# A change to a kernel

A Trainium2 kernel in raw Bass. Each change is traced through the code before it is run; then its result is given, and at the end why.

## The inputs

From the reference program:

~~~python
kernel_name = 'mk_xattn_ffn_d4_seqx_r8_913e8e'
~~~

The reference program's inputs, by name, type and shape:

~~~text
x: float32 [8, 256, 128]
ctx_1024: float32 [8, 64, 128]
L0_xattn_Wq: float32 [128, 128]
L0_xattn_Wkv: float32 [128, 16]
L0_xattn_Wo: float32 [128, 128]
L0_ffn_norm_g: float32 [128]
L0_ffn_norm_b: float32 [128]
L0_ffn_slot_g: float32 [128]
L0_ffn_slot_b: float32 [128]
L0_ffn_scale: float32 [1]
L0_ffn_slot_embeds: float32 [16, 64, 128]
L0_ffn_Wg: float32 [16, 128, 256]
L0_ffn_bg: float32 [16, 256]
L0_ffn_Wu: float32 [16, 128, 256]
L0_ffn_bu: float32 [16, 256]
L0_ffn_Wd: float32 [16, 256, 128]
L0_ffn_bd: float32 [16, 128]
L1_xattn_w_sim: float32 [384]
L1_xattn_b_sim: float32 [1]
L1_xattn_W_qv: float32 [512, 128]
L1_xattn_b_qv: float32 [128]
L1_ffn_gate_w: float32 [64, 128]
L1_ffn_gate_bias: float32 [64]
L1_ffn_Wg: float32 [64, 88, 128]
L1_ffn_Wu: float32 [64, 88, 128]
L1_ffn_Wd: float32 [64, 128, 88]
L1_ffn_Sg: float32 [176, 128]
L1_ffn_Su: float32 [176, 128]
L1_ffn_Sd: float32 [128, 176]
L2_xattn_Wq_w: float32 [128, 128]
L2_xattn_Wq_b: float32 [128]
L2_xattn_Wk_w: float32 [128, 128]
L2_xattn_Wk_b: float32 [128]
L2_xattn_Wv_w: float32 [128, 128]
L2_xattn_Wv_b: float32 [128]
L2_ffn_router_w: float32 [8, 128]
L2_ffn_w1: float32 [128, 1536]
L2_ffn_w2: float32 [1536, 128]
L3_xattn_Wk: float32 [128, 128]
L3_xattn_Wv: float32 [128, 128]
L3_xattn_bv: float32 [128]
L3_xattn_Wq: float32 [128, 128]
L3_xattn_bq: float32 [128]
L3_xattn_Wo: float32 [128, 128]
L3_xattn_bo: float32 [128]
L3_ffn_w1: float32 [512, 128]
L3_ffn_conv_w: float32 [512, 1, 3]
L3_ffn_conv_b: float32 [512]
L3_ffn_w2: float32 [128, 512]
~~~

## The kernel

This version passes the check below. Parts that the changes do not touch are left out, as marked.

~~~python
from contextlib import ExitStack
import concourse.bass as bass
from concourse import mybir
ALU = mybir.AluOpType
ACT = mybir.ActivationFunctionType
AX = mybir.AxisListType
F32 = mybir.dt.float32
BF16 = mybir.dt.bfloat16
F32R = mybir.dt.float32r
P = 128
B, N, D = 8, 256, 128
C = 64
T = B * N
NT = T // P
TB = N // P
NG = NT // 4
# ... lines 17 to 20 left out
E1, I1 = 64, 88
NC1 = E1 * I1 // P
G1 = 8
RG = 4
# ... lines 25 to 40 left out
def build_program(nc, A, out):
    with ExitStack() as ctx:
        def sb(name, shape, dt=F32):
            return ctx.enter_context(nc.sbuf_tensor(name, shape, dt))
        def sem(name):
            return ctx.enter_context(nc.semaphore(name))
        psum = ctx.enter_context(nc.psum_tensor("psum", [P, 8, 512], F32))
# ... lines 48 to 51 left out
        ident = sb("ident", [P, P])
# ... lines 53 to 78 left out
        gw1 = sb("gw1", [P, E1])
        gbias = sb("gbias", [P, E1])
# ... lines 81 to 99 left out
        arena = sb("arena", [P, ARENA])
        with ExitStack() as first:
            egu = first.enter_context(nc.sbuf_tensor("egu", [P, 2, 2 * F0], F32))
            edn = first.enter_context(nc.sbuf_tensor("edn", [P, 2, F0], F32))
            tail = first.enter_context(nc.sbuf_tensor("tail", [P, TAIL], F32))
        w2r = sb("w2r", [P, 2, NC2, 2 * P], F32R)
        taken = [0]
        def carve(*shape, dt=F32):
            n = 1
            for k in shape:
                n *= k
            words = n if dt == F32 else (n + 1) // 2
            if taken[0] < ARENA < taken[0] + words:
                taken[0] = ARENA
            v = arena[:, taken[0]:taken[0] + words] if taken[0] < ARENA else tail[:, taken[0] - ARENA:taken[0] - ARENA + words]
            taken[0] += words
            assert taken[0] <= ARENA + TAIL, taken[0]
            if dt != F32:
                v = v.bitcast(dt)
            if len(shape) == 2:
                v = v.rearrange("p (a b) -> p a b", a=shape[0])
            elif len(shape) == 3:
                v = v.rearrange("p (a b c) -> p a b c", a=shape[0], b=shape[1])
            elif len(shape) == 4:
                v = v.rearrange("p (a b c d) -> p a b c d", a=shape[0], b=shape[1], c=shape[2])
            return v
# ... lines 126 to 144 left out
        taken[0] = 0
        PT = carve(NC0, T)
        eo_from = taken[0]
        slotsT = carve(E0, B, S0)
        taken[0] = eo_from
        eo = carve(NC0, B, D + 1)
        rinvA = carve(NT)
        at_experts = taken[0]
# ... lines 153 to 157 left out
        taken[0] = at_experts
# ... lines 159 to 164 left out
        taken[0] = at_experts + B * 2 * S0
# ... lines 166 to 168 left out
        taken[0] = 0
# ... lines 170 to 186 left out
        in_routing = taken[0]
        taken[0] = 0
        rwb = carve(RG, T)
        silS = carve(2 * NG, 512)
        taken[0] = max(taken[0], in_routing)
        sc1 = carve(NT, E1)
        sfc = carve(NT, E1)
        t1 = carve(NT, E1)
        t2 = carve(NT, E1)
        t3 = carve(NT, E1)
        gs = carve(NT, G1)
        gkeep = carve(NT, G1)
# ... lines 199 to 212 stand in the diff
        v2 = carve(B, D)
        s2 = carve(NT, C)
        e2 = carve(NT, C)
# ... lines 216 to 219 left out
        taken[0] = 0
# ... lines 221 to 231 left out
        taken[0] = 0
# ... lines 233 to 236 left out
        taken[0] = max(taken[0], 9776)
# ... lines 238 to 244 left out
        taken[0] = 24096
        sel2 = carve(2, P, dt=BF16)
        w2q = carve(NC3, D, dt=BF16)
        taken[0] = 8192
        convB = carve(3, HID3)
        taken[0] = 10464
        w3f = carve(3, HID3)
        taken[0] = 19432
        conv_bias = carve(HID3)
        taken[0] = 12000
# ... lines 255 to 278 left out
        wgu_lo = sem("wgu_lo")
        wdn_hi = sem("wdn_hi")
# ... lines 281 to 287 stand in the diff
        ranking = sem("ranking")
        sgu_halves = sem("sgu_halves")
# ... lines 290 to 355 left out
        qv_ready = sem("qv_ready")
        rl_mm = sem("rl_mm")
# ... lines 358 to 369 stand in the diff
        gate_ready = sem("gate_ready")
        up_ready = sem("up_ready")
# ... lines 372 to 404 left out
        gi_sb = sem("gi_sb")
        l2_ready = sem("l2_ready")
# ... lines 407 to 412 stand in the diff
            return (L == 0 and g > 0) or (L == 1 and g < NG - 1) or (L == 5 and g < 1) or (L in (4, 6) and g in (1, 3))
        STATS_BY_POOL = ((1, 0), (1, 1))
# ... lines 415 to 433 left out
        def sgu(half, w, c=None):
            at = slice(SH1 * I1 * w, SH1 * I1 * (w + 1)) if c is None else slice(SH1 * I1 * w + I1 * c, SH1 * I1 * w + I1 * (c + 1))
# ... lines 436 to 446 left out
        def twice(ap):
            return ap.rearrange("p (b j) -> p b j", j=C).unsqueeze(2).broadcast_to([P, ap.shape[1] // C, 2, C])
# ... lines 449 to 467 left out
        def _(sp):
            xt = A["x"].rearrange("(t p) d -> p t d", p=P)
            sp.dma_start(X[:, 0:4, :], xt[:, 0:4, :]).then_inc(x_in[0], 16)
            for dst, src in ((ctxT[:, :], A["ctxT"]), (wk0[:, :], A["wk0"])):
                sp.dma_start(dst, src).then_inc(w_k0, 16)
            sp.dma_start(wq0[:, :], A["wq0"]).then_inc(w_l0, 16)
            sp.dma_start(X[:, 4:8, :], xt[:, 4:8, :]).then_inc(x_in[1], 16)
            for dst, src in ((ctxTd, A["ctxTd"]), (wv0[:, :], A["wv0"])):
                sp.dma_start(dst, src).then_inc(w_l0, 16)
            for g in range(2, NG):
                sp.dma_start(X[:, 4 * g:4 * g + 4, :], xt[:, 4 * g:4 * g + 4, :]).then_inc(x_in[g], 16)
            for dst, src in ((slot_raw, A["slots"].rearrange("(t p) d -> p t d", p=P)), (cols[:, 0:NCOL], A["cols"]),
                             (scal[:, :], A["scal"].partition_broadcast(P)), (wo0[:, :], A["wo0"]), (ebias[:, :, :], A["ebias"]),
                             (rows[:, :, :], A["rows"].partition_broadcast(P))):
                sp.dma_start(dst, src).then_inc(w_slots, 16)
            for k in range(2):
                sp.dma_start(egu[:, k, :], A["egu"][k, :, :]).then_inc(egu_in[k], 16)
                sp.dma_start(edn[:, k, :], A["edn"][k, :, :]).then_inc(edn_in[k], 16)
            sp.dma_start(gbias[:, :], A["gbias"].partition_broadcast(P)).then_inc(w_rest, 16)
            for dst, name in ((wqv, "wqv"), (gw1, "gw1"), (sgT, "sgT"), (suT, "suT"), (sdT, "sdT"), (wq2, "wq2"), (wk2, "wk2"),
                              (wv2, "wv2"), (rw2, "rw2"), (wq3, "wq3"), (wk3, "wk3"), (wv3, "wv3"), (wo3, "wo3")):
                whole = dst[:, :, :] if len(A[name].shape) == 3 else dst[:, :]
                sp.dma_start(whole, A[name]).then_inc(w_rest, 16)
            def load_egu(e, k, free):
                sp.wait_ge(wgu_lo, free)
                sp.dma_start(egu[:, k, :], A["egu"][bass.ds(e, 1), :, :].rearrange("a p n -> (a p) n")).then_inc(egu_in[k], 16)
            def load_edn(e, k, free):
                sp.wait_ge(ed_ready, free)
                sp.dma_start(edn[:, k, :], A["edn"][bass.ds(e, 1), :, :].rearrange("a p n -> (a p) n")).then_inc(edn_in[k], 16)
# ... lines 497 to 499 left out
            sp.wait_ge(eg_ready, 1)
            sp.dma_start(w1f, A["w1f"]).then_inc(w_rest, 16)
            sp.dma_start(w2f, A["w2f"]).then_inc(w_rest, 16)
            with sp.Fori(1, E0 // 2 - 1) as i:
# ... lines 504 to 508 left out
            sp.wait_ge(x_done, 2 * NT)
            sp.dma_start(ctx_tok, A["ctx"].rearrange("(q p) d -> p q d", p=P)).then_inc(ctx_in, 16)
            def load_gu(c, k, free):
                sp.wait_ge(wgu_lo, free + STEPS0)
                sp.dma_start(w1gu(k), A["w1"][bass.ds(c, 1), :, 0:2 * P].rearrange("a p n -> (a p) n")).then_inc(egu_in[k], 16)
            def load_dn(c, k, free):
                sp.wait_ge(wdn_lo, free)
                sp.dma_start(w1dn(k), A["w1"][bass.ds(c, 1), :, 2 * P:3 * P].rearrange("a p n -> (a p) n")).then_inc(edn_in[k], 16)
            for k in range(2):
                load_gu(k, k, 0)
                load_dn(k, k, 0)
            def load_pair(i):
                for k in range(2):
                    load_gu(i * 2 + (k + 2), k, i * 2 + (k + 1))
                    load_dn(i * 2 + (k + 2), k, i * 2 + (k + 1))
# ... lines 524 to 535 stand in the diff
            with sp.Fori(1, NC1 // 2 - 1) as i:
                load_pair(i)
            sp.dma_start(w2all, A["w2"]).then_inc(w2_in, 16)
            sp.wait_ge(ctx_in, 16)
            sp.dma_start(ctx_twice.rearrange("p b j -> p (b j)"), A["ctxTd"]).then_inc(ctx_in, 16)
            ot = out.rearrange("(t p) d -> p t d", p=P)
            parts = ((0, 4), (4, 8), (8, 12), (12, 14), (14, 15), (15, 16))
            for a, b in parts:
                sp.wait_ge(x_done, 7 * NT + b)
                sp.dma_start(ot[:, a:b, :], X[:, a:b, :]).then_inc(out_done, 16)
            sp.wait_ge(out_done, 16 * len(parts))
        @block.gpsimd
        def _(pool):
            step = [0]
            def then(ins):
                step[0] += 1
                ins.then_inc(pool_step, 1)
                pool.wait_ge(pool_step, step[0])
# ... lines 554 to 557 left out
            then(pool.memset(ident[:, :], 0.0))
            pool.affine_select(out=ident[:, :], in_=ident[:, :], compare_op=ALU.not_equal, fill=1.0, base=0,
# ... lines 560 to 575 left out
            pool.tensor_copy(identb[:, :], ident[:, :])
            def ln_power(L, g):
                s = slice(4 * g, 4 * g + 4)
                if L in LAST_ALONE and g == NG - 1:
                    three = slice(NT - 4, NT - 1)
                    s = slice(NT - 1, NT)
# ... lines 582 to 586 left out
                if applied_by_act(L, g):
                    pool.tensor_tensor(stats[:, s, 0], wide(zero[:, :], 4), mv[:, s, 0], ALU.subtract)
# ... lines 589 to 595 left out
                if applied_behind(L, g):
# ... lines 597 to 601 left out
                    then(pool.tensor_tensor(xn[:, s, :], X[:, s, :], wide(mv[:, s, 0:1], 4, D), ALU.subtract))
                    pool.tensor_tensor(xn[:, s, :], xn[:, s, :], wide(rstd[:, s].unsqueeze(2), 4, D), ALU.mult).then_inc(ln_xn, 1)
# ... lines 604 to 606 left out
            def experts0_low():
                gate_up0_low(0, 0, 0)
                def shifted(b, j):
# ... lines 610 to 612 left out
                    pool.tensor_tensor(part, part, wide(shift_row(b).unsqueeze(1), 2, N), ALU.subtract).then_inc(pt_shifted, 1)
                def expert_pair(i, last=False):
                    for k in range(2):
                        for f in range(2):
# ... lines 617 to 619 left out
                            if later(i, 1):
# ... lines 621 to 637 left out
            def experts1_low():
                for m in range(2 * NG):
                    pool.wait_ge(sil_s, m + 1)
                    if m in (0, 3):
                        pool.wait_ge(ranking, 1 + m // 3)
# ... lines 643 to 660 stand in the diff
                        weights = not (last and ahead == RG)
                        if s % 4 == 1 and weights and (later(j, 1) or s > 1):
# ... lines 663 to 670 stand in the diff
                with pool.Fori(1, NC1 // RG - 1) as j:
                    chunk_group(j)
                chunk_group(NC1 // RG - 1, True)
# ... lines 674 to 677 left out
            def w2_low(part):
                c = slice(NC2 // 2 * part, NC2 // 2 * (part + 1))
# ... lines 680 to 684 left out
            def quantised_norm():
                def scaled(g):
                    s = slice(4 * g, 4 * g + 4)
                    pool.wait_ge(qi_done, 2 * g + 1)
                    pool.tensor_tensor(qa[:, s, :], xn[:, s, :], wide(qs3[:, s].unsqueeze(2), 4, D), ALU.mult).then_inc(ln_rstd, 1)
                for g in range(NG):
                    s = slice(4 * g, 4 * g + 4)
# ... lines 692 to 694 left out
                    then(pool.tensor_tensor(xn[:, s, :], X[:, s, :], wide(mv[:, s, 0:1], 4, D), ALU.subtract))
                    pool.tensor_tensor(xn[:, s, :], xn[:, s, :], wide(rstd[:, s].unsqueeze(2), 4, D), ALU.mult).then_inc(ln_xn, 1)
                    scaled(g)
            for L in range(LAYERS):
                if L == 7:
# ... lines 700 to 703 left out
                    pool.memset(share.bitcast(F32), 1.0 / C).then_inc(pool_made, 1)
                    quantised_norm()
                    continue
                if L == 0:
                    def keys(b):
                        pool.tensor_tensor(kbd[:, b], wide(krep[:, b * C:(b + 1) * C].unsqueeze(1), H0 // 2, C),
                                           wide(rowmask[:, :].unsqueeze(2), H0 // 2, C), ALU.mult).then_inc(kbd_done[1], 1)
# ... lines 711 to 728 left out
                    def token_norm(g):
                        s, half, sq = slice(4 * g, 4 * g + 4), slot_half[:, 0:4, :], slot_sq[:, 0:4, :]
# ... lines 731 to 734 left out
                        then(pool.tensor_tensor(xn[:, s, :], X[:, s, :], wide(mv[:, s, 0:1], 4, D), ALU.subtract))
# ... lines 736 to 740 left out
                        pool.tensor_tensor(xn[:, s, :], xn[:, s, :], wide(rstd[:, s].unsqueeze(2), 4, D), ALU.mult).then_inc(ln_xn, 1)
# ... lines 742 to 745 left out
                    then(pool.tensor_tensor(slot_n, slot_raw, wide(srstd[:, 2, :].unsqueeze(2), ES // P, D), ALU.subtract))
# ... lines 747 to 750 left out
                    pool.tensor_tensor(slot_n, slot_n, wide(srstd[:, 1, :].unsqueeze(2), ES // P, D), ALU.mult).then_inc(se_n, 1)
# ... lines 752 to 757 left out
                if L == 1:
                    for k in range(4 * B):
                        pool.wait_ge(brec_done, k + 1)
                        pool.tensor_tensor(qb[:, k % 4], qb[:, k % 4], wide(recB[:, k % 4].unsqueeze(2), 2, N), ALU.mult)\
# ... lines 762 to 766 left out
                    pool.memset(eo[:, :, :, D:D + 1], 1.0).then_inc(pool_made, 1)
                if L == 2:
                    pool.wait_ge(ln_xn, NG * 2 + NG)
                    pool.wait_ge(bt_norm, 1)
                    pool.tensor_tensor(X[:, :, :], X[:, :, :], wide(rows[:, ROW["qv1_b"], :].unsqueeze(1), NT, D), ALU.add)\
# ... lines 772 to 779 left out
                if L == 4:
# ... lines 781 to 788 left out
                    last.then_inc(pool_made, 1)
                    w2_low(0)
                if L == 5:
                    pool.wait_ge(ln_xn, NG * 5 + NG)
                    for g in range(NG):
                        r = slice(512 * g, 512 * g + 512)
                        pool.wait_ge(xh_hi, E0 + NG + g + 1)
                        pool.tensor_tensor(norm_half(g, 1), xnT[:, r], norm_half(g, 0).bitcast(F32), ALU.subtract).then_inc(xh_lo, 1)
                    pool.wait_ge(rw_done, NG + 1)
# ... lines 798 to 804 left out
        def _(act):
            def copy(dst, src):
                return act.activation(dst, src, ACT.Copy)
# ... lines 808 to 934 left out
            def expert_pair(i, last=False):
                for k in range(2):
                    for f in range(2):
                        n = i * 4 + (2 * k + f)
                        if f == 0:
                            if later(n, 1):
                                gate_up0_high(n + 1, i, k, 1)
                        elif k == 0:
                            gate_up0_high(n + 1, i, 1, 0)
                        elif not last:
# ... lines 945 to 948 left out
                        if f == 0 and later(i, 1):
                            eo_evac(i * 2 + (k - 2), k, i - 1 if k == 0 and later(i, 2) else None)
                        if f == 0 and k == 0 and later(i, 2):
# ... lines 952 to 999 left out
            def gate_up1_high(c, slot, loaded):
                act.wait_ge(egu_in[slot], loaded)
                if later(c, 2):
                    act.wait_ge(up_ready, c * NG - NG)
                copy(wgu[:, slot, 0, :], w1gu(slot)).then_inc(wgu_hi, 1)
            def down1_high(c, slot, loaded):
                act.wait_ge(edn_in[slot], loaded)
                if later(c, 2):
# ... lines 1008 to 1011 left out
            def routed1(hf):
                act.wait_ge(rl_mm, hf + 1)
                act.activation(sc1[:, 8 * hf:8 * hf + 8, :], bank(hf).rearrange("p (t e) -> p t e", e=E1), ACT.Sigmoid).then_inc(rl_sig, 1)
# ... lines 1015 to 1021 left out
            for g in range(NG):
                r = slice(512 * g, 512 * g + 512)
# ... lines 1024 to 1031 left out
            def silu1(n, k):
                act.wait_ge(gate_ready, n + 1)
                if later(n, 2):
                    act.wait_ge(prod_done, n - 1)
                act.activation(sil[:, k, :], bank(k), ACT.Silu).then_inc(nl_done, 1)
            def hidden1_high(n, s):
                act.wait_ge(hid_done, n + 1)
                if later(n, 4):
                    act.wait_ge(down_done, n - 3)
                copy(hh[:, s % 4, 0, :], h1[:, s % 2, :]).then_inc(hh_hi, 1)
            for m in range(2 * NG):
                act.wait_ge(sg_ready, m + 1)
                act.activation(silS[0:I1, m, :], psum[0:I1, 3 + m % 2, :], ACT.Silu)
                copy(uS[0:I1, m, :], psum[0:I1, 5 + m % 2, :]).then_inc(sil_s, 1)
                if m == 5:
                    gate_up1_high(1, 1, 8 * E0 + 16)
            silu1(0, 0)
            silu1(1, 1)
# ... lines 1050 to 1058 stand in the diff
            row_copy(0, 1)
            row_copy(0, 3)
            hidden1_high(0, 0)
            def chunk_group1(j, last=False):
                for s in range(4 * RG):
                    if later(j, 1) or s >= 2:
                        silu1(j * (4 * RG) + s, s % 2)
                    ahead = s // 4 + 1
                    weights = not (last and ahead == RG)
                    if not later(j, 1) and s == 2:
                        row_copy(1, 1)
                    if later(j, 1) or s > 1:
# ... lines 1071 to 1076 stand in the diff
                        down1_high(j * RG + ahead, ahead % 2, j * (8 * RG) + (8 * E0 + 16 * (ahead // 2) + 16))
            chunk_group1(0)
            with act.Fori(1, NC1 // RG - 1) as j:
                chunk_group1(j)
            chunk_group1(NC1 // RG - 1, True)
# ... lines 1082 to 1095 left out
            def w2_high(part):
                c = slice(NC2 // 4 * part, NC2 // 4 * (part + 1))
# ... lines 1098 to 1134 left out
            def tokens5(g):
                r = slice(512 * g, 512 * g + 512)
# ... lines 1137 to 1155 left out
            def hidden2_high(n):
                act.wait_ge(hid_done, DONE1 + n + 1)
                if n >= 4:
# ... lines 1159 to 1167 stand in the diff
            for q in range(NG):
                row2(NG + q)
                hidden2_high(q)
# ... lines 1171 to 1219 left out
            def integers_in(u):
                q, ks = STEPS3[u]
                c = slice(NC3 * ks[0], NC3 * (ks[-1] + 1))
# ... lines 1223 to 1266 left out
        def _(dve):
            step = [0]
            def then(ins):
                step[0] += 1
                ins.then_inc(dve_step, 1)
                dve.wait_ge(dve_step, step[0])
            def ln_stats(L, g):
# ... lines 1274 to 1287 left out
                s = slice(4 * g, 4 * g + 4)
# ... lines 1289 to 1348 left out
            def token_scales(g):
# ... lines 1350 to 1353 left out
                dve.reciprocal(qs3[:, r], rs3[:, r]).then_inc(qi_done, 1)
# ... lines 1355 to 1367 left out
            dve.tensor_tensor(kbd[:, 0], wide(krep[:, 0:C].unsqueeze(1), H0 // 2, C),
                              wide(rowmask[:, :].unsqueeze(2), H0 // 2, C), ALU.mult).then_inc(kbd_done[0], 1)
# ... lines 1370 to 1380 left out
            for t in range(NT + 3):
                if t < NT:
# ... lines 1383 to 1387 left out
                    dve.tensor_tensor(simS[:, t % 2], sim, wide(mx0[:, t % 2, :].unsqueeze(2), H0, C), ALU.subtract).then_inc(sim_used, 1)
# ... lines 1389 to 1403 left out
            def brec(k):
# ... lines 1405 to 1407 left out
                dve.reciprocal(recB[:, k % 4, :], sumB[:, k % 4, :]).then_inc(brec_done, 1)
# ... lines 1409 to 1451 left out
            def expert_pair(i, last=False):
                for k in range(2):
                    for f in range(2):
# ... lines 1455 to 1462 left out
                        if f == 0 and k == 0 and later(i, 2):
# ... lines 1464 to 1481 left out
            def weight_scales():
                dve.wait_ge(wsum_mm, 1)
                then(dve.tensor_scalar(wm, psum[:, 1, 0:2], 1.0 / (D * HID3), 1e-5, ALU.mult, ALU.max))
                dve.reciprocal(wr, wm).then_inc(wq_done, 1)
            def integer_weights(part):
# ... lines 1487 to 1490 left out
                elif part < 4:
                    dve.wait_ge(wq_done, k + 2)
                    dve.tensor_scalar(both[k], both[k], MAGIC + 1.0, MAGIC - 1.0, ALU.min, ALU.max).then_inc(wq_done, 1)
                elif part == 4:
# ... lines 1495 to 1503 left out
            for t in range(NT):
# ... lines 1505 to 1507 left out
                then(dve.reciprocal(rinvA[:, t:t + 1], psum[:, 2 + t % 4, D:D + 1]))
# ... lines 1509 to 1517 left out
            for hf in range(2):
                r = slice(8 * hf, 8 * hf + 8)
# ... lines 1520 to 1524 left out
                dve.tensor_tensor(s1[:, r, :], sim, wide(mx1[:, r].unsqueeze(2), 8, C), ALU.subtract).then_inc(sim_sub, 1)
            for hf in range(2):
                r = slice(8 * hf, 8 * hf + 8)
                dve.wait_ge(sim_exp, hf + 1)
                then(dve.tensor_reduce(den1[:, r], e1[:, r, :], AX.X, ALU.add))
                then(dve.reciprocal(rden1[:, r], den1[:, r]))
                dve.tensor_tensor(e1n[:, r, :], e1[:, r, :], wide(rden1[:, r].unsqueeze(2), 8, C), ALU.mult).then_inc(e1_norm, 1)
# ... lines 1532 to 1535 left out
            then(dve.reciprocal(bsm[0:B, 2:3], bsm[0:B, 1:2]))
# ... lines 1537 to 1553 left out
            def routing():
                for hf in range(2):
                    r = slice(8 * hf, 8 * hf + 8)
                    dve.wait_ge(rl_sig, hf + 1)
                    last = dve.tensor_tensor(sfc[:, r, :], sc1[:, r, :], wide(gbias[:, :].unsqueeze(1), 8, E1), ALU.add)
# ... lines 1559 to 1562 left out
                tmp = t3.rearrange("p t (g j) -> p (t g) j", j=8)
# ... lines 1564 to 1566 left out
                for k in (2, 1):
                    x0, x1, y = slice(at, at + k), slice(at + k, at + 2 * k), slice(at + 2 * k, at + 3 * k)
# ... lines 1569 to 1582 left out
                dve.scalar_tensor_tensor(t1.rearrange("p t (g j) -> p (t g) j", j=8),
                                         wide(gkeep.rearrange("p t g -> p (t g)").unsqueeze(2), NT * G1, 8), -3.0e38,
# ... lines 1585 to 1589 left out
                for t in range(NT):
                    last = dve.match_replace(t2[:, t, :], top8[:, t, :], t1[:, t, :], -3.0e38)
                then(last)
# ... lines 1593 to 1602 stand in the diff
            def row_copy(e, q):
                dve.wait_ge(rb_mm, e * NG + q + 1)
                dve.tensor_copy(rwb[:, e, 512 * q:512 * q + 512], bank(4 + q)).then_inc(rb_sb[1], 1)
            def hidden1(n, s):
                k, own = s % 2, slice(512 * (s % 4), 512 * (s % 4) + 512)
# ... lines 1608 to 1611 left out
                if later(n, 2):
                    dve.wait_ge(hh_hi, n - 1)
                    dve.wait_ge(hh_lo, n - 1)
                dve.tensor_tensor(h1[:, k, :], bank(2 + k), rwb[:, s // 4, own], ALU.mult).then_inc(hid_done, 1)
            for s in range(4 * RG):
# ... lines 1617 to 1628 stand in the diff
            with dve.Fori(1, NC1 // RG - 1) as j:
                for s in range(4 * RG):
                    hidden1(j * (4 * RG) + s, s)
            for s in range(4 * RG):
                hidden1(UNITS1 - 4 * RG + s, s)
# ... lines 1634 to 1636 left out
            def softmax(n, hf):
                r = slice(8 * hf, 8 * hf + 8)
# ... lines 1639 to 1641 left out
                dve.tensor_tensor(s2[:, r, :], sim, wide(mx2[:, r].unsqueeze(2), 8, C), ALU.subtract).then_inc(sim_sub, 1)
            def denominators(n, hf):
                r = slice(8 * hf, 8 * hf + 8)
                dve.wait_ge(sim_exp, 2 * n + hf + 3)
                then(dve.tensor_reduce(den2[:, r], e2[:, r, :], AX.X, ALU.add))
                then(dve.reciprocal(rden2[:, r], den2[:, r]))
# ... lines 1648 to 1661 left out
            def two_best(hf):
                ts, r = range(8 * hf, 8 * hf + 8), slice(8 * hf, 8 * hf + 8)
# ... lines 1664 to 1676 left out
            then(dve.reciprocal(rs2[:, 1, :], rs2[:, 0, :]))
            then(dve.tensor_tensor(cw2, rest2, pr2, ALU.mult))
            then(dve.tensor_tensor(cw2, cw2, wide(rs2[:, 1, :].unsqueeze(2), NT, E2), ALU.mult))
            then(dve.tensor_copy(cpk[:, :, 0:E2], cw2))
            then(dve.tensor_tensor(cw2, cw2, cpk[:, :, 0:E2], ALU.subtract))
# ... lines 1682 to 1699 stand in the diff
                dve.scalar_tensor_tensor(v2w[:, n % 3, :], bank(q), 0.0, cB[:, 0 if n < 4 * NG else 1, 512 * q:512 * q + 512], ALU.max, ALU.mult)\
                    .then_inc(prod_done, 1)
            def hidden2(n):
# ... lines 1703 to 1734 left out
            def quant_scale(u):
                q, ks = STEPS3[u]
                r = slice(2 * q + ks[0], 2 * q + ks[-1] + 1)
# ... lines 1738 to 1740 left out
                dve.reciprocal(qs4[:, r], am4[:, r]).then_inc(qs4_done, 1)
# ... lines 1742 to 1785 left out
        def _(pe):
# ... lines 1787 to 1792 left out
            def busy(k, n):
                for _ in range(n):
                    mm(psum[:, k, 0:P], ident[:, :], ident[:, :])
            def ln_transpose(L, g):
# ... lines 1797 to 1808 left out
                for j in range(4):
                    last = pe.transpose(psum[:, into, P * j:P * j + P], xn[:, 4 * g + j, :], ident[:, :])
# ... lines 1811 to 1814 left out
            def token_rows(g):
                pe.wait_ge(ln_xn, g + 1)
                for j in range(4):
                    last = pe.transpose(psum[:, 4, P * j:P * j + P], xn[:, 4 * g + j, :], ident[:, :])
# ... lines 1819 to 2027 left out
            pe.wait_ge(pool_made, 1)
# ... lines 2029 to 2052 left out
            def sim_T(q):
                pe.wait_ge(simT_sb, q + 2)
                for a in range(TB):
                    last = pe.transpose(psum[:, 2 + q // 2, 256 * (q % 2) + P * a:256 * (q % 2) + P * a + P],
                                        simT[:, q, P * a:P * a + P], ident[:, :])
# ... lines 2058 to 2071 left out
            for a in range(TB):
                last = pe.transpose(psum[0:B, 7, P * a:P * a + P], mx1b[:, B * a:B * a + B], ident[:, :])
            last.then_inc(bt_tp, 1)
            for u in range(NT // 2):
# ... lines 2076 to 2078 left out
                last = pe.transpose(psum[:, 4 + u // 4, P * (u % 4):P * (u % 4) + P],
                                    e1n[:, 2 * u:2 * u + 2, :].rearrange("p r j -> p (r j)"), ident[:, :])
# ... lines 2081 to 2083 left out
            for a in range(TB):
                last = pe.transpose(psum[:, 7, 256 + B * a:256 + B * a + B], btn[0:B, P * a:P * a + P], ident[0:B, 0:B])
            last.then_inc(bt_tp, 1)
            def attended(b):
                q, r = b // 2, b % 2
                pe.wait_ge(aT_sb, q // 2 + 1)
                own = slice(C * r, C * r + C)
# ... lines 2091 to 2109 left out
            def routing_logits(g):
                pe.wait_ge(ln_xnT, 3 * NG + g + 1)
                for t in range(4 * g, 4 * g + 4):
                    last = mm(psum[:, t // 8, E1 * (t % 8):E1 * (t % 8) + E1], xnT[:, P * t:P * t + P], gw1[:, :])
# ... lines 2114 to 2152 left out
            def gate_up1(n, s, slot):
                q, k = s % 4, s % 2
                if later(n, 2):
                    pe.wait_ge(nl_done, n - 1)
                product(bank(k), lambda h: wgu[:, slot, h, 0:P], lambda h: norm_half(q, h)).then_inc(gate_ready, 1)
                if later(n, 2):
# ... lines 2159 to 2166 left out
            def shared_down(g):
                pe.wait_ge(hs_done, 2 * g + 2)
                if g:
                    pe.wait_ge(sil_s, 2 * NG if g > 1 else 2 * NG - 1)
                for j in range(4):
                    for c in range(SH1):
                        last = mm(psum[:, SD_BANKS[g], P * j:P * j + P], uS[0:I1, 2 * g + c, P * j:P * j + P], sdT[:, c, :], c == 0, c == SH1 - 1)
                last.then_inc(sd_ready, 1)
# ... lines 2175 to 2191 stand in the diff
                    slot = s // 4 % 2
                    if s % 4 == 0:
                        pe.wait_ge(wgu_lo, j * RG + (s // 4 + 1) + STEPS0)
                    if first and s == 1:
                        pe.wait_ge(sil_s, 2 * NG - 1)
                    if not first or s:
                        gate_up1(j * (4 * RG) + s, s, slot)
                    if first and s < 3:
                        if s == 1:
                            for g in range(NG):
                                shared_down(g)
# ... lines 2203 to 2215 stand in the diff
            pe.wait_ge(rl_sig, 2)
            pe.wait_ge(wgu_lo, 1 + STEPS0)
            gate_up1(0, 0, 0)
# ... lines 2219 to 2221 left out
            with pe.Fori(1, NC1 // RG - 1) as j:
                chunk_group1(j)
            chunk_group1(NC1 // RG - 1, False, True)
            def outputs1_T(g):
# ... lines 2226 to 2230 left out
                for j in range(4):
                    last = pe.transpose(psum[:, g, P * j:P * j + P], oT[:, 512 * g + P * j:512 * g + P * j + P], ident[:, :])
# ... lines 2233 to 2245 left out
            def values_row(into, row):
                mm(bank(into).rearrange("p (b d) -> p b d", d=D), ones[0:1, :],
                   rows[0:1, ROW[row], :].unsqueeze(1).broadcast_to([1, B // 2, D]), True, False)
# ... lines 2249 to 2256 left out
            def pairs_T(n, hf):
                pe.wait_ge(sim_exp, 2 * n + hf + 3)
                for b in range(4 * hf, 4 * hf + 4):
                    last = pe.transpose(psum[:, PAIRS_T[n] + hf, P * (b % 4):P * (b % 4) + P],
                                        e2[:, TB * b:TB * b + TB, :].rearrange("p r j -> p (r j)"), ident[:, :])
                last.then_inc(e2_tp, 1)
            def attend(n, L, t, vals):
                b, own = t // TB, slice(C * (t % TB), C * (t % TB) + C)
# ... lines 2265 to 2335 left out
                    pe.wait_ge(v2_sb, 3)
                product(bank(q), lambda h: w2part(h, c, 0), lambda h: norm_half(q, h)).then_inc(up_ready, 1)
# ... lines 2338 to 2344 stand in the diff
                pe.wait_ge(hh_lo, DONE1 + n + 1)
                mm(bank(4 + q), w2part(0, c, 1), hh[:, n % 4, 1, :], False, c == NC2 - 1).then_inc(down_done, 1)
            def combine_rows2():
                pe.wait_ge(rw_done, NG + 1)
                for q in range(2):
                    half = bank(4 + 3 * q).bitcast(BF16)
                    for j in range(8):
# ... lines 2352 to 2364 stand in the diff
                for j in range(4):
                    last = pe.transpose(psum[:, g, P * j:P * j + P], o2T[:, 512 * g + P * j:512 * g + P * j + P], ident[:, :])
# ... lines 2367 to 2399 left out
            def tokens_T(g):
# ... lines 2401 to 2405 left out
                for j in range(4):
                    last = pe.transpose(psum[:, 2 + g % 2, P * j:P * j + P], qa[:, 4 * g + j, :], ident[:, :])
# ... lines 2408 to 2421 left out
            def integers_T(u):
# ... lines 2423 to 2426 left out
                elif u and u not in STEP_BANKS:
# ... lines 2428 to 2449 left out
            busy(0, 14)
            tokens_T(0)
# ... lines 2452 to 2458 stand in the diff
                if turn == 1:
                    pe.wait_ge(x_done, 7 * NT)
# ... lines 2461 to 2479 left out
def kernel(**inputs):
# ... lines 2481 to 2496 left out
    def spread(a):
        return a.reshape(RG, 16, I1 // 8, 8, D).transpose(2, 0, 1, 3, 4).reshape(NC1, P, D)
# ... lines 2499 to 2551 left out
~~~

## The check

Each version is built for the chip and then run in the instruction-level simulator with its race detector on. The run must end, and the outputs must be finite and agree with the reference within bounds. A version can fail by a data race, a semaphore race, a deadlock, NaN or inf, wrong values, a read of memory that it has not written, or a refusal by the build. The simulator fills memory that was never written with NaN and refuses most reads of bytes that still belong to an earlier tile.

## Change 1, to the kernel above

~~~diff
--- before.py
+++ after.py
@@ -199,14 +199,13 @@
         topg = carve(NT, 8)
         top8 = carve(NT, 8)
         rsum1 = carve(2, NT)
-        rw = carve(2, NT, E1)[:, 0]
+        taken[0] += 2 * NT * E1
         oT = carve(T)
         sil = carve(2, 512)
         h1 = carve(2, 512)
         taken[0] = ARENA
         uS = carve(2 * NG, 512)
-        rw8 = silS.rearrange("p q (t m) -> p q t m", t=4)
-        rwf = uS[:, 0:NG, :].rearrange("p q n -> p (q n)")
+        rw8 = [a.rearrange("p q (t m) -> p q t m", t=4) for a in (silS, uS)]
         taken[0] = 0
         k2T = carve(B * C)
         kq2 = carve(B * C)
@@ -281,7 +280,6 @@
         wdn_lo = sem("wdn_lo")
         hh_hi = sem("hh_hi")
         hh_lo = sem("hh_lo")
-        rwb_in = [sem("rwb_third"), sem("rwb_fourth")]
         x_done = sem("x_done")
         ln_var = sem("ln_var")
         var_three = sem("var_three")
@@ -358,12 +356,13 @@
         rl_sig = sem("rl_sig")
         rw_done = sem("rw_done")
         rw_tp = sem("rw_tp")
+        rw_scale = sem("rw_scale")
         rw_sb = [sem("rw_sb_dve"), sem("rw_sb_act")]
         sg_ready = sem("sg_ready")
         sil_s = sem("sil_s")
         hs_done = sem("hs_done")
         sd_ready = sem("sd_ready")
-        sd_sb = sem("sd_then_rwf_sb")
+        sd_sb = sem("sd_sb")
         rb_mm = sem("rb_mm")
         rb_sb = [sem("rb_sb_act"), sem("rb_sb_dve")]
         pool_made = sem("pool_made")
@@ -407,6 +406,11 @@
         block = ctx.enter_context(nc.Block())
         def wide(ap, *shape):
             return ap.broadcast_to([P, *shape])
+        def repeated_weights(engine, e, q):
+            r = slice(4 * q, 4 * q + 4)
+            return engine.tensor_tensor(rw8[e // 2][:, e % 2 * NG + q].rearrange("p t (e i) -> p t e i", i=8),
+                                        wide(t3[:, r, 16 * e:16 * e + 16].unsqueeze(3), 4, 16, 8),
+                                        wide(rsum1[:, 1, r].unsqueeze(2).unsqueeze(3), 4, 16, 8), ALU.mult)
         def later(step, k):
             return not isinstance(step, int) or step >= k
         def applied_behind(L, g):
@@ -524,12 +528,7 @@
             load_gu(2, 0, 1)
             load_dn(2, 0, 1)
             load_gu(3, 1, 2)
-            sp.wait_ge(sd_sb, 2 * NG)
-            for e in range(2, RG):
-                for i in range(8):
-                    sp.dma_start(rwb[i:P:8, e, :], rwf[16 * e:16 * e + 16, :]).then_inc(rwb_in[e - 2], 16)
-                if e == 2:
-                    load_dn(3, 1, 2)
+            load_dn(3, 1, 2)
             sp.wait_ge(hid_done, 1)
             sp.dma_start(convB, A["conv"][0:3].partition_broadcast(P)).then_inc(conv_in, 16)
             sp.dma_start(conv_bias, A["conv"][3].partition_broadcast(P)).then_inc(conv_in, 16)
@@ -643,18 +642,17 @@
                     pool.tensor_tensor(uS[0:I1, m, :], uS[0:I1, m, :], silS[0:I1, m, :], ALU.mult).then_inc(hs_done, 1)
                     if m == 5:
                         gate_up1_low(1, 1)
-                pool.wait_ge(hs_done, 2 * NG)
-                for k in range(2 * NG):
-                    e, q = k // NG, k % NG
-                    pool.wait_ge(rw_done, q + 1)
-                    pool.tensor_copy(rw8[:, k].rearrange("p t (e i) -> p t e i", i=8),
-                                     wide(rw[:, 4 * q:4 * q + 4, 16 * e:16 * e + 16].unsqueeze(3), 4, 16, 8)).then_inc(pool_made, 1)
+                pool.wait_ge(rw_scale, 1)
+                def repeated(e):
+                    if e == 2:
+                        pool.wait_ge(sd_ready, NG)
+                    for q in range(NG):
+                        repeated_weights(pool, e, q).then_inc(pool_made, 1)
+                repeated(1)
                 def add_shared(g):
                     pool.wait_ge(sd_sb, g + 1)
                     r = slice(4 * g, 4 * g + 4)
                     pool.tensor_tensor(X[:, r, :], X[:, r, :], oT[:, 512 * g:512 * g + 512].rearrange("p (t d) -> p t d", t=4), ALU.add)
-                add_shared(0)
-                add_shared(1)
                 def chunk_group(j, last=False):
                     for s in range(4 * RG):
                         ahead = s // 4 + 1
@@ -663,8 +661,12 @@
                             gate_up1_low(j * RG + ahead, ahead % 2)
                         if later(j, 1) or s:
                             hidden1_low(j * (4 * RG) + (s - 1), s - 1)
-                        if not later(j, 1) and s in (1, 2):
-                            add_shared(s + 1)
+                        if not later(j, 1) and s == 1:
+                            repeated(2)
+                        if not later(j, 1) and s == 2:
+                            repeated(3)
+                        if not later(j, 1) and 4 <= s < 4 + NG:
+                            add_shared(s - 4)
                         if s % 4 == 3 and weights:
                             down1_low(j * RG + ahead, ahead % 2)
                 chunk_group(0)
@@ -1050,9 +1052,6 @@
             for g in range(NG):
                 act.wait_ge(sd_ready, g + 1)
                 copy(oT[:, 512 * g:512 * g + 512], bank(SD_BANKS[g])).then_inc(sd_sb, 1)
-            for q in range(NG):
-                act.wait_ge(rw_tp, q + 1)
-                copy(rwf[0:E1, 512 * q:512 * q + 512], psum[0:E1, 4 + q, :]).then_inc(sd_sb, 1)
             def row_copy(e, q):
                 act.wait_ge(rb_mm, e * NG + q + 1)
                 copy(rwb[:, e, 512 * q:512 * q + 512], bank(4 + q)).then_inc(rb_sb[0], 1)
@@ -1071,6 +1070,10 @@
                         hidden1_high(j * (4 * RG) + (s - 1), s - 1)
                     if not later(j, 1) and s == 2:
                         row_copy(1, 3)
+                    if not later(j, 1) and s == 3:
+                        for r in (2, 3):
+                            row_copy(r, 1)
+                            row_copy(r, 3)
                     if s % 4 == 0 and weights and (later(j, 1) or s):
                         gate_up1_high(j * RG + ahead, ahead % 2, j * (8 * RG) + (8 * E0 + 16 * (ahead // 2) + 16))
                     if s % 4 == 2 and weights:
@@ -1159,9 +1162,9 @@
                     act.wait_ge(down_done, DONE1 + n - 3)
                 copy(hh[:, n % 4, 0, :], h2[:, n % 2, :]).then_inc(hh_hi, 1)
             def row2(k):
-                act.wait_ge(rb_mm, 2 * NG + k + 1)
+                act.wait_ge(rb_mm, 4 * NG + k + 1)
                 copy(cB[:, k // NG, 512 * (k % NG):512 * (k % NG) + 512], bank(4 + k % NG)).then_inc(rb_sb[0], 1)
-            act.wait_ge(rw_tp, NG + 2)
+            act.wait_ge(rw_tp, 2)
             copy(cT[0:3 * E2, 1024:2048], bank(7).bitcast(BF16)[0:3 * E2, :]).then_inc(rw_sb[1], 1)
             for k in range(1, NG):
                 row2(k)
@@ -1593,10 +1596,11 @@
                 then(dve.scalar_tensor_tensor(t3, t2, -3.0e38, sc1, ALU.is_equal, ALU.mult))
                 then(dve.tensor_reduce(rsum1[:, 0, :], t3, AX.X, ALU.add))
                 then(dve.tensor_scalar(rsum1[:, 0, :], rsum1[:, 0, :], 1e-20, 0.4, ALU.add, ALU.mult))
-                then(dve.reciprocal(rsum1[:, 1, :], rsum1[:, 0, :]))
+                dve.reciprocal(rsum1[:, 1, :], rsum1[:, 0, :]).then_inc(rw_scale, 1)
+                dve.wait_ge(rw_scale, 1)
+                dve.wait_ge(hs_done, 2 * NG)
                 for q in range(NG):
-                    r = slice(4 * q, 4 * q + 4)
-                    dve.tensor_tensor(rw[:, r, :], t3[:, r, :], wide(rsum1[:, 1, r].unsqueeze(2), 4, E1), ALU.mult).then_inc(rw_done, 1)
+                    repeated_weights(dve, 0, q).then_inc(rw_done, 1)
             norm_low(3, 2)
             norm_low(3, 3)
             routing()
@@ -1617,12 +1621,10 @@
                 if s < 2:
                     row_copy(0, 2 * s)
                 if s == 2:
-                    row_copy(1, 0)
-                    row_copy(1, 2)
-                if s < 2 * NG:
-                    dve.wait_ge(rb_sb[1 - s % 2], s // 2 + 1)
-                elif s % NG == 0:
-                    dve.wait_ge(rwb_in[s // NG - 2], 16 * 8)
+                    for e in range(1, RG):
+                        row_copy(e, 0)
+                        row_copy(e, 2)
+                dve.wait_ge(rb_sb[1 - s % 2], s // 2 + 1)
                 hidden1(s, s)
                 if s >= 4 and s % 2 == 0 and s < 14:
                     integer_weights(s // 2 - 2)
@@ -1682,18 +1684,18 @@
             then(dve.tensor_copy(cpk[:, :, E2:2 * E2], cw2))
             then(dve.tensor_tensor(cw2, cw2, cpk[:, :, E2:2 * E2], ALU.subtract))
             dve.tensor_copy(cpk[:, :, 2 * E2:3 * E2], cw2).then_inc(rw_done, 1)
-            dve.wait_ge(rw_tp, NG + 1)
+            dve.wait_ge(rw_tp, 1)
             dve.tensor_copy(cT[0:3 * E2, 0:1024], bank(4).bitcast(BF16)[0:3 * E2, :]).then_inc(rw_sb[0], 1)
-            dve.wait_ge(rb_mm, 2 * NG + 1)
+            dve.wait_ge(rb_mm, 4 * NG + 1)
             dve.tensor_copy(cB[:, 0, 0:512], bank(4)).then_inc(rb_sb[1], 1)
             def weighted2(n):
                 dve.wait_ge(up_ready, DONE1 + n + 1)
                 if n == 0:
-                    dve.wait_ge(rb_sb[1], NG + 1)
+                    dve.wait_ge(rb_sb[1], 2 * NG + 1)
                 elif n < NG:
-                    dve.wait_ge(rb_sb[0], NG + n)
+                    dve.wait_ge(rb_sb[0], 2 * NG + n)
                 elif n == 4 * NG:
-                    dve.wait_ge(rb_sb[0], 3 * NG - 1)
+                    dve.wait_ge(rb_sb[0], 4 * NG - 1)
                 if n >= 3:
                     dve.wait_ge(hid_done, DONE1 + n - 2)
                 q = n % NG
@@ -2175,17 +2177,15 @@
             def routing_rows():
                 for q in range(NG):
                     pe.wait_ge(sd_sb, SD_BANKS.index(4 + q) + 1)
-                    pe.wait_ge(rw_done, q + 1)
-                    for j in range(4):
-                        last = pe.transpose(psum[0:E1, 4 + q, P * j:P * j + P], rw[:, 4 * q + j, :], ident[:, :])
-                    last.then_inc(rw_tp, 1)
-                for q in range(NG):
-                    pe.wait_ge(sd_sb, NG + q + 1)
                     spread_turn(0, q)
             def spread_turn(e, q):
-                pe.wait_ge(pool_made, 1 + e * NG + q + 1)
+                if e:
+                    pe.wait_ge(pool_made, 1 + (e - 1) * NG + q + 1)
+                    pe.wait_ge(rb_sb[1 - q % 2], 2 * (e - 1) + q // 2 + 1)
+                else:
+                    pe.wait_ge(rw_done, q + 1)
                 for j in range(4):
-                    last = pe.transpose(psum[:, 4 + q, P * j:P * j + P], rw8[:, e * NG + q, j, :], ident[:, :])
+                    last = pe.transpose(psum[:, 4 + q, P * j:P * j + P], rw8[e // 2][:, e % 2 * NG + q, j, :], ident[:, :])
                 last.then_inc(rb_mm, 1)
             def chunk_group1(j, first=False, last=False):
                 for s in range(4 * RG):
@@ -2203,13 +2203,15 @@
                             routing_rows()
                         if s == 2:
                             for q in range(NG):
-                                pe.wait_ge(rb_sb[1 - q % 2], q // 2 + 1)
                                 spread_turn(1, q)
                         continue
+                    if first and s == 3:
+                        for k in range(2 * NG, 4 * NG):
+                            spread_turn(k // NG, k % NG)
                     if s % 4 == 3:
                         pe.wait_ge(wdn_lo, j * RG + (s // 4 + 1))
                     if first and s < 3 + NG:
-                        pe.wait_ge(rb_sb[s % 2], 2 + (s - 3) // 2 + 1)
+                        pe.wait_ge(rb_sb[s % 2], 6 + (s - 3) // 2 + 1)
                     down1(j * (4 * RG) + (s - 3), s - 3, slot if s % 4 == 3 else 1 - slot, first and s < 7, last and s == 4 * RG - 1)
             pe.wait_ge(xh_lo, NG + E0)
             shared_gate_up(1)
@@ -2338,7 +2340,7 @@
             def down2(n):
                 c, q = n // NG, n % NG
                 if n < NG:
-                    pe.wait_ge(rb_sb[0], 2 * NG + n)
+                    pe.wait_ge(rb_sb[0], 3 * NG + n)
                 pe.wait_ge(hh_hi, DONE1 + n + 1)
                 mm(bank(4 + q), w2part(1, c, 1), hh[:, n % 4, 0, :], c == 0, False)
                 mm(bank(4 + q), w2part(0, c, 1), hh[:, n % 4, 0, :], False, False)
@@ -2352,13 +2354,13 @@
                         last = pe.transpose(half[0:3 * E2, P * j:P * j + P], cpk[:, 8 * q + j, :], identb[:, :])
                     last.then_inc(rw_tp, 1)
                 busy(6, 2)
-                pe.wait_ge(pool_made, 2 * NG + 2)
+                pe.wait_ge(pool_made, 3 * NG + 2)
                 for k in range(2 * NG):
                     e, q = k // NG, k % NG
                     if k in (0, 2):
                         pe.wait_ge(rw_sb[k // 2], 1)
                     if e:
-                        pe.wait_ge(rb_sb[q == 0], NG + 1 if q == 0 else NG + q)
+                        pe.wait_ge(rb_sb[q == 0], 2 * NG + 1 if q == 0 else 2 * NG + q)
                     mm(bank(4 + q), sel2[0:3 * E2, e, :], cT[0:3 * E2, 512 * q:512 * q + 512]).then_inc(rb_mm, 1)
             def outputs2_T(g):
                 pe.wait_ge(o2_sb, g + 1)
@@ -2452,7 +2454,7 @@
             for t in range(12, NT):
                 attend(1, 6, t, vo3)
             busy(0, 2)
-            pe.wait_ge(pool_made, 2 * NG + 3)
+            pe.wait_ge(pool_made, 3 * NG + 3)
             pe.wait_ge(w3_lo, 3)
             pe.wait_ge(cb_lo, 1)
             for turn in range(PAIRS):
~~~

### Trace

1. The hunks in order.
 - Buffers: `rw` becomes reserved space. `rw8` becomes the list `(silS, uS)`, each [P, 8, 512], and `rwf` goes.
 - Semaphores: `rwb_in` goes, `rw_scale` is new.
 - New helper `repeated_weights(engine, e, q)`: t3 × rsum1[:,1], written to `rw8[e//2]`.
 - SP: the 16 row DMAs and `sd_sb` wait go; `load_dn(3, 1, 2)` stays.
 - Pool: `hs_done` and `rw_done` waits become `rw_scale`; `repeated(1)` comes first, `repeated(2)` at s=1, `repeated(3)` at s=2; `add_shared` moves to s=4..7.
 - ACT: `rwf` copies go; at s=3 it copies rows (2,1), (2,3), (3,1), (3,3).
 - ACT layer 5: `rb_mm` and `rw_tp` thresholds are renumbered.
 - DVE: `routing` signals `rw_scale`, waits `hs_done`, writes e=0. At s=2 it copies rows (e,0), (e,2) for e=1..3. Later thresholds are renumbered.
 - PE: turns for e=1 at s=2, for e=2,3 at s=3; `down1` and layer-5 waits are renumbered.

2. Addresses. `rwb` is 4×2048 = 8192 words from 0, and `silS` is 8192..12288. Starting the next views at 12288: five of 1024 reach 17408, four of 128 reach 17920, rsum1 reaches 17952, the reserved 2048 reach 20000, oT 22048, sil 23072, h1 24096. That last equals the later `taken[0] = 24096`, so the base fits. `taken[0] += 2 * NT * E1` keeps every later offset. All new operands are SBUF, which Pool and DVE may use; the views have 4×16×8 = 512 elements per row, matching.

3. Could the `convB` DMA at 8192 destroy `silS` rows still to be transposed, now that the `sd_sb` wait is gone? SP still runs `load_dn(3, 1, 2)` first, which waits `wdn_lo` at 2. Pool's `down1_low(1)` stands at s=3, after `hidden1_low(2)`. That follows DVE's unit 2, which stands behind `row_copy(3, 2)` and so `rb_mm` 15. All the e=0 and e=1 turns are behind that, so the DMA is late enough. `conv_bias` at 19432 falls in the reserved words, clear of t3 (16384..17408) and rsum1.

4. Is `uS` free for e=2,3? Pool waits `sd_ready` at NG = 4, raised by the PE `shared_down` matmuls that read `uS`. Those matmuls wait on `hs_done`, so Pool's earlier writes precede them. Closed.

5. Is `silS` free for e=0,1? DVE waits `hs_done` at 8 before rows 0..3. Pool lost its own `hs_done` wait: its multiplications m=4..7 read rows 4..7, then `repeated(1)` writes them. Both are on one engine and on matching partitions. The Trainium skill, on the GPSIMD page, says each core starts N+1 only after its share of N, so a core's earlier reads precede its write. Whether the detector wants a semaphore there is not shown; it stays a minor doubt.

6. Counters. `pool_made`: 1 + 12 = 13, then 14 and 15, equal to 3·NG+2 and 3·NG+3. `rb_mm`: 16 in layer 1, so 4·NG+k+1 fits. `rb_sb[1]`: 8 in layer 1, then 9 = 2·NG+1. `rb_sb[0]`: 8, then row2 k=1..7 give 9..15; 4·NG−1 = 15 and 3·NG+n fit. `rw_tp`: 1 and 2 fit. `rw_done`: 4 + 1 = NG+1. `down1` first use: s=3 needs `rb_sb[1]` 7 = row (3,0), s=4 needs `rb_sb[0]` 7 = row (3,1). The numbers are consistent.

7. Do the engines reach these counts? First group, j=0, unit by unit.
 - PE s=1: `gate_up1(1)`, `shared_down`, turns (0,0..3): `rb_mm` 4.
 - ACT before the group: rows (0,1), (0,3), so `rb_sb[0]` = 2, then `hidden1_high(0)` on `hid_done` 1.
 - DVE s=0, 1: rows (0,0), (0,2), units 0 and 1: `rb_sb[1]` = 2, `hid_done` = 2.
 - PE s=2: `gate_up1(2)`, turns (1,0..3), `rb_mm` 8.
 - ACT s=2: `silu1(2, 0)`, row (1,1), `hidden1_high(1)` on `hid_done` 2, row (1,3): `rb_sb[0]` = 4.
 - Pool s=1, 2: `hidden1_low(0)`, `repeated(2)`, `hidden1_low(1)`, `repeated(3)`; these need no unit past 1.

8. Now s=3 on PE. `gate_up1(3)` goes with `nl_done` 2. Then turns k=8..15 run in order, each waiting `rb_sb[1 - q % 2]` at `2 * (e - 1) + q // 2 + 1`. (2,0): `rb_sb[1]` 3, DVE's row (1,0). (2,1): `rb_sb[0]` 3, met. (2,2): `rb_sb[1]` 4, DVE's row (1,2). (2,3): `rb_sb[0]` 4, met by row (1,3). (3,0): `rb_sb[1]` 5, DVE's row (2,0), which needs `rb_mm` 9. `rb_mm` is then 13. (3,1): `rb_sb[0]` 5, which is ACT's row (2,1).

9. When does ACT copy row (2,1)? At s=3 its order is `silu1(3, 1)`, then `hidden1_high(j * (4 * RG) + (s - 1), s - 1)`, that is n=2, and only then the new `if not later(j, 1) and s == 3` block. `hidden1_high(2, 2)` begins with `act.wait_ge(hid_done, n + 1)`, that is 3.

10. Who raises `hid_done` to 3? Only DVE's `hidden1(2, 2)`. At s=2 DVE first runs `for e in range(1, RG): row_copy(e, 0); row_copy(e, 2)`. The last, `row_copy(3, 2)`, waits `rb_mm` at 3·4+2+1 = 15. PE has 13 and is held at turn (3,1), so 14 and 15 cannot come. DVE copies row (3,0) at 13 and stops at row (3,2).

11. Does any other increment break it? `rb_sb[0]` is incremented only by ACT's copies and, in layer 1, `rb_mm` only by PE's turns. `hid_done` counts units from 0, as `hidden1_high(0, 0)` on 1 and `DONE1 + n + 1` later show. The lines left out in `hidden1` lie behind the stuck `row_copy`, so they cannot help. The ring is DVE → `rb_mm` 15 → PE → `rb_sb[0]` 5 → ACT → `hid_done` 3 → DVE. In the old code DVE at s=2 copied only (1,0) and (1,2), whose turns needed ACT's rows (0,1), (0,3), copied before the group.

12. Weighing. Memory hand-overs and totals hold, with the Pool rewrite of `silS` a mere possibility. The three-engine ring closes on every schedule in the first chunk group, through program order alone. Forecast: the run stops there and never ends.

Verdict before the run: it deadlocks (chance of passing: 3 in 100).

### Result

The version failed with a data race.

~~~text
RaceCondition: Single-core race (core 0)
WRITE(arena) without proper synchronization with prior op READ(arena) which is Pool instruction #227, but this WRITE is only synchronized with Pool instructions through #222.
Prior Instruction I-631 :  PL TensorTensor wait:S[sil_s]>=5 out=[dt.float32@tail_set+2048:[[4608, 88], [1, 512]]] in=[dt.float32@tail_set+2048:[[4608, 88], [1, 512]], dt.float32@arena_set+10240:[[25340, 88], [1, 512]]] op=AluOpType.mult  update:S[hs_done]++1
Current Instruction I-641 :  PL TensorTensor wait:S[rw_scale]>=1 out=[dt.float32@arena_set+10240:[[25340, 128], [1, 512]]] in=[dt.float32@arena_set+16400:[[25340, 128], [64, 4], [1, 16], [0, 8]], dt.float32@arena_set+17936:[[25340, 128], [1, 4], [0, 16], [0, 8]]] op=AluOpType.mult  update:S[pool_made]++1
Prior Instruction Traceback:
  File 
~~~

## Trying a fix

Step 5 names this pair but leaves it a minor doubt. Pool #227, I-631, is the multiply with m=4 (`sil_s` 5), reading `silS` at 8192 + 4·512 = 10240 and raising `hs_done`. I-641, the first write of `repeated(1)`, overwrites row 4 there. Its `rw_scale` wait covers Pool only through #222; the detector does not take queue order as completion. Deleting Pool's `hs_done` wait set this off, so waiting for all 8 multiplies must return; it also covers rows 5 to 7 and the `uS` writes of `repeated(2)` and `repeated(3)`. The traceback is cut. The ring of steps 8 to 11 stands behind this race: ACT's rows (2,1) to (3,3) must precede `hidden1_high(2, 2)`. Moving them keeps DVE's copies ahead of unit 2, which step 3 relies on.

~~~diff
--- before.py
+++ after.py
@@ -643,4 +643,5 @@
                     if m == 5:
                         gate_up1_low(1, 1)
+                pool.wait_ge(hs_done, 2 * NG)
                 pool.wait_ge(rw_scale, 1)
                 def repeated(e):
@@ -1067,12 +1068,12 @@
                     if not later(j, 1) and s == 2:
                         row_copy(1, 1)
+                    if not later(j, 1) and s == 3:
+                        for r in (2, 3):
+                            row_copy(r, 1)
+                            row_copy(r, 3)
                     if later(j, 1) or s > 1:
                         hidden1_high(j * (4 * RG) + (s - 1), s - 1)
                     if not later(j, 1) and s == 2:
                         row_copy(1, 3)
-                    if not later(j, 1) and s == 3:
-                        for r in (2, 3):
-                            row_copy(r, 1)
-                            row_copy(r, 3)
                     if s % 4 == 0 and weights and (later(j, 1) or s):
                         gate_up1_high(j * RG + ahead, ahead % 2, j * (8 * RG) + (8 * E0 + 16 * (ahead // 2) + 16))
~~~

`hs_done` at 8 orders every multiply before Pool's rewrites. ACT now reaches row (2,1) after `silu1(3, 1)`, which needs only units 0 and 1, so PE's turn (3,1) gets `rb_sb[0]` 5 and `rb_mm` reaches 16; DVE then runs unit 2. All counter totals stay as in step 6. The remaining risk is a left-out writer of `t3`, `silS` or `uS` space that the later reads overtake, which the first message would have hidden. A pass is more likely than not. Chance of passing: 80 in 100.

The patched version passed the check.

The pass bears out both hunks together; the ring hunk was not run alone, and the patched version was not run on a chip. The patch cures both faults and keeps the change; Pool's start on `repeated(1)` waits for all multiplications. Two "must"s are too strong: `hs_done` waits of 5 to 8, one per row, would do, and only row (2,1) has to precede `hidden1_high(2, 2)`. "needs only units 0 and 1" rests partly on left-out lines.

## Why change 1 failed

The deciding rule, from the message, is that Pool program order alone does not order this write after that read. Before the change `pool.wait_ge(hs_done, 2 * NG)` did. The new wait cannot stand in for it: DVE raises `rw_scale` before its own `dve.wait_ge(hs_done, 2 * NG)`.

For this pair only the checker objects. Both operands start at partition 0, so one core reads and rewrites the same partitions, and the GPSIMD page of the Trainium skill says a core starts N+1 after its share of N.

The ring has its own rule: a wait that can only be met through an increment standing behind it, along the program order of several engines, is never met. By the code it would hang a chip too; the hang itself was not run.

The trace in hindsight. Step 5 had the exact pair: "m=4..7 read rows 4..7, then `repeated(1)` writes them". It then let same-core order settle the matter and left "a minor doubt". That argument fits the chip, but the race detector does not accept it, a question that step 5 had left open.

The printed code spoke against this. The removed wait was Pool waiting on its own increments, and Pool's `then` helper does the same with `pool_step`. Tracing where `rw_scale` is raised would have shown that it does not replace that wait.

Step 12 ranked wrongly. I-641 comes before Pool's `chunk_group(0)`, while the ring needs DVE to have finished units 0 and 1 and PE to be at s=3. The race could therefore be reported first.

Steps 8 to 10 recount correctly: PE stops at `rb_mm` 13, and DVE needs 15. Step 11 names the ring rightly but says too much of the old code: of ACT's row copies, PE needed only (0,1) to get through turn (1,2), and (0,3) stood before turn (1,3). That ring follows from the code and the patched version lacks it, but the first run ended before showing it.

To carry over. When a change removes a Pool wait on Pool's own semaphore and a later Pool instruction rewrites what an earlier one read, or uses what it wrote, check that another wait carries the earlier completion. A semaphore raised before its engine waits on that completion does not carry it through that wait.
